# A change to a kernel

A Trainium2 kernel in raw Bass. Each change is traced through the code before it is run; then its result is given, and at the end why.

## The inputs

From the reference program:

~~~python
kernel_name = 'mk_xattn_ffn_d1_seqx_r8_2118c0'
~~~

The reference program's inputs, by name, type and shape:

~~~text
x: float32 [32, 64, 256]
ctx_512: float32 [32, 64, 64]
L0_ffn_router_w: float32 [64, 256]
L0_ffn_gate_up_proj: float32 [64, 128, 256]
L0_ffn_down_proj: float32 [64, 256, 64]
L0_ffn_shared_gate_w: float32 [64, 256]
L0_ffn_shared_up_w: float32 [64, 256]
L0_ffn_shared_down_w: float32 [256, 64]
L0_ffn_shared_expert_gate_w: float32 [1, 256]
~~~

## The kernel

This version passes the check below. Parts that the changes do not touch are left out, as marked.

~~~python
from contextlib import ExitStack
import concourse.bass as bass
from concourse import mybir
F32 = mybir.dt.float32
F32R = mybir.dt.float32r
BF16 = mybir.dt.bfloat16
I32 = mybir.dt.int32
U32 = mybir.dt.uint32
ALU = mybir.AluOpType
ACT = mybir.ActivationFunctionType
AX = mybir.AxisListType.X
P = 128
B, S, C = 32, 64, 256
KS, KD = 64, 64
KV, G, D = 8, 4, 8
T = B * S // P
CH = C // P
E, I, TOPK = 64, 64, 8
N = B * S
EPS = 1e-5
SCALE = float(D) ** -0.5
CAP = P + N
ROW = C + 2 * TOPK
FS = 3 * I + 1
TILES = -(-((N * TOPK + E * (P - 1)) // P) // 4) * 4
BIG = float(1 << 20)
WCH = 4
class Steps:
    def __init__(self, sem, *names):
        self.sem, self.names = sem, names
    def mark(self, ins, name):
        assert name in self.names
        return ins.then_inc(self.sem, 1)
# ... lines 34 to 39 stand in the diff
        for u in range(unroll):
            step(i * unroll + u if u else i * unroll, u)
    for s in range(rounds, rounds + lag):
        step(s, s % unroll)
def hold(eng, passed):
    eng.sem_inc(passed, 1)
def live(s, lag, rounds):
    return not isinstance(s, int) or 0 <= s - lag < rounds
def later(s, n):
    return not isinstance(s, int) or s >= n
RSQRT = ["v", "guess"] + [f"n{i}{c}" for i in range(3) for c in "abc"]
# ... lines 51 to 60 left out
def at(i):
    return bass.ds(i, 1)
def moe_block(nc, x, ctx_, router_w, gate_up, down, sh_gate, sh_up, sh_down, sh_weight, out):
# ... lines 64 to 67 left out
    with ExitStack() as ctx:
        def sb(name, shape, dt=F32):
            return ctx.enter_context(nc.sbuf_tensor(name, shape, dt))
        keep = dict(
            w_gu=sb("w_gu", [P, E, CH, P]),
            w_dn=sb("w_dn", [I, E, C]),
            acc=sb("acc", [P, T, C]),
            w_fs=sb("w_fs", [P, CH, FS]),
            w_sd=sb("w_sd", [I, C]),
            mean=sb("mean", [P, T, 2]),
            rstd=sb("rstd", [P, T]),
            ident=sb("ident", [P, P]),
            kvmask=sb("kvmask", [P, KV]),
            pick=sb("pick", [64, 32, 64], F32R),
            before=sb("before", [P, P], BF16),
            ones=sb("ones", [P, P], BF16),
            iota_e=sb("iota_e", [P, E]),
# ... lines 85 to 90 stand in the diff
        route(nc, keep, lists, ctx_)
        experts(nc, keep, lists, results)
        combine(nc, keep, results, out_tiles)
def prepare(nc, k, lists, x_tiles, router_w, gate_up, down, sh_gate, sh_up, sh_down, sh_weight):
    w_gu, w_dn, acc, w_fs, w_sd = k["w_gu"], k["w_dn"], k["acc"], k["w_fs"], k["w_sd"]
    mean, rstd, ident, kvmask, pick = k["mean"], k["rstd"], k["ident"], k["kvmask"], k["pick"]
    before, ones, iota_e, list_base, dest = k["before"], k["ones"], k["iota_e"], k["list_base"], k["dest"]
    chunks = E // WCH
    with ExitStack() as ctx:
        def sb(name, shape, dt=F32):
            return ctx.enter_context(nc.sbuf_tensor(f"prepare_{name}", shape, dt))
        def sem(name):
            return ctx.enter_context(nc.semaphore(f"prepare_{name}"))
# ... lines 104 to 108 left out
        stats = sb("stats", [P, T, 6])
        sel32 = sb("sel32", [64, 32])
        rs_tmp = sb("rs_tmp", [P, 3, T])
        ps_gu = [ctx.enter_context(nc.psum_tensor(f"prepare_ps_gu{u}", [P, 2, CH, P], F32)) for u in range(2)]
        ps_dn = [ctx.enter_context(nc.psum_tensor(f"prepare_ps_dn{u}", [I, 2, C], F32)) for u in range(2)]
        ps_fs = ctx.enter_context(nc.psum_tensor("prepare_ps_fs", [P, 2, FS], F32))
        ps_sd = ctx.enter_context(nc.psum_tensor("prepare_ps_sd", [I, C], F32))
# ... lines 116 to 119 left out
        passed = sem("passed")
# ... lines 121 to 124 left out
        dve_rs = Steps(sem("dve_rs"), *RSQRT)
# ... lines 126 to 140 left out
            def step(s, u):
                if later(s, 2):
                    pe_chunk.wait(sp, s - 2, "dn1")
                    hold(sp, passed)
                sp.dma_start(gu_in[u][:, :, :], gu_dram[at(s)].rearrange("n f e c -> (n f) e c")
                             ).then_inc(gu_loaded[u], 16)
                for h in range(CH):
                    sp.dma_start(dn_in[u][:, h, :, :],
                                 dn_dram[at(s), h].rearrange("n p e i -> (n p) e i")).then_inc(gu_loaded[u], 16)
# ... lines 150 to 160 left out
            def step(s, u):
                for h in range(2):
                    pe_chunk.wait(act, s, f"gu{h}")
                    act_chunk.mark(nc.scalar.copy(w_gu[:, bass.ds(s * WCH + 2 * h, 2), :, :], ps_gu[h][:, :, :, :]),
                                   f"gu{h}")
# ... lines 166 to 203 left out
            def step(s, u):
                for h in range(2):
                    pe_chunk.wait(dve, s, f"dn{h}")
                    dve_chunk.mark(dve.tensor_copy(w_dn[:, bass.ds(s * WCH + 2 * h, 2), :], ps_dn[h][:, :, :]),
                                   f"dn{h}")
# ... lines 209 to 219 left out
        def _(pool):
# ... lines 221 to 234 left out
            pool.memset(filler[:, C:C + TOPK], -1.0).then_inc(filler_made, 2)
# ... lines 236 to 246 left out
            pool.iota(iota_e[:, :], [[1, E]], base=0, channel_multiplier=0, allow_small_or_imprecise_dtypes=True)
            pool.iota(list_base[:, :], [[CAP, E]], base=P, channel_multiplier=0, allow_small_or_imprecise_dtypes=True)
            pool.iota(dest[:, :, :], [[P * TOPK, T], [1, TOPK]], base=-int(BIG), channel_multiplier=TOPK,
                      allow_small_or_imprecise_dtypes=True)
            pool.memset(k["chosen"][:, 0, :], 0.0)
def route(nc, k, lists, ctx_):
# ... lines 253 to 258 stand in the diff
        def sem(name):
            return ctx.enter_context(nc.semaphore(f"route_{name}"))
        def psum(name, shape):
            return ctx.enter_context(nc.psum_tensor(f"route_{name}", shape, F32))
# ... lines 263 to 268 stand in the diff
        q_hi = [sb(f"q_hi{u}", [P, 2, G, S], F32R) for u in range(2)]
        q_lo = [sb(f"q_lo{u}", [P, 2, G, S], F32R) for u in range(2)]
        negmax = sb("negmax", [P, 2, 4, KV])
        negmax_t = sb("negmax_t", [64, P], F32R)
        probs = [sb(f"probs{b}", [P, 4, G * S]) for b in range(2)]
        rden = sb("rden", [P, 4, KV])
# ... lines 275 to 289 stand in the diff
        silu = sb("silu", [P, I])
        hid = sb("hid", [P, I])
        hid_t = sb("hid_t", [I, P])
        top_e = sb("top_e", [P, TOPK])
# ... lines 294 to 305 stand in the diff
        ps_qb = ps_q[:, :, :].rearrange("p g (b s) -> p b g s", b=2)
        ps_s = [psum(f"ps_s{u}", [P, KV, KS]) for u in range(2)]
        ps_t = psum("ps_t", [P, 4, G * S])
        ps_v = psum("ps_v", [P, 512])
# ... lines 310 to 321 stand in the diff
        shift_made = sem("shift_made")
# ... lines 323 to 349 stand in the diff
        @block.sync
# ... lines 351 to 357 stand in the diff
                sp.dma_start(key_in[u][:, :], ctx_keys[at(s)].rearrange("n p d -> (n p) d")).then_inc(kv_loaded[u], 16)
                for c in range(2):
                    sp.dma_start(val_in[u][c * KS:(c + 1) * KS, :, :],
                                 ctx_vals[at(s)].rearrange("n t b d -> (n t) b d")).then_inc(kv_loaded[u], 16)
# ... lines 362 to 379 stand in the diff
                for c in range(2):
                    rows = slice(c * KS, (c + 1) * KS)
# ... lines 382 to 562 stand in the diff
                for b in range(2):
                    for g in range(2):
                        rows = slice(g * S, (g + 1) * S)
                        o = attn[b * S:(b + 1) * S, :].rearrange("p (v h g d) -> p h v g d", h=2, g=2, d=D)[:, :, :, g, :]
                        r = rden[rows, 2 * b:2 * b + 2, :].rearrange("p h (v o) -> p h v o", o=1)
# ... lines 568 to 640 stand in the diff
                x_t = acc[:, at(s), :].rearrange("p o c -> p (o c)")
# ... lines 642 to 666 stand in the diff
                pool.memset(vals[u][:, :, :, :], 0.0).then_inc(zeroed, 1)
            pool.wait_ge(zeroed, 2)
            for u in range(2):
# ... lines 670 to 684 stand in the diff
def experts(nc, k, lists, results):
    w_gu, w_dn, ident, ones, chosen = k["w_gu"], k["w_dn"], k["ident"], k["ones"], k["chosen"]
    with ExitStack() as ctx:
        def sb(name, shape, dt=F32):
            return ctx.enter_context(nc.sbuf_tensor(f"experts_{name}", shape, dt))
        def sem(name):
            return ctx.enter_context(nc.semaphore(f"experts_{name}"))
        def psum(name, shape):
            return ctx.enter_context(nc.psum_tensor(f"experts_{name}", shape, F32))
        U = 4
        rows = [sb(f"rows{u}", [P, ROW]) for u in range(U)]
        rows_t = [sb(f"rows_t{u}", [P, CH, P]) for u in range(2)]
        silu = [sb(f"silu{u}", [P, I]) for u in range(2)]
        hid = [sb(f"hid{u}", [P, I]) for u in range(2)]
        hid_t = [sb(f"hid_t{u}", [I, P]) for u in range(2)]
        made = [sb(f"made{u}", [P, C]) for u in range(U)]
        junk = sb("junk", [P, U, TOPK])
        goes_f = sb("goes_f", [P, U])
        goes = [sb(f"goes{u}", [P, 1], I32) for u in range(U)]
        ps_t = [psum(f"ps_t{u}", [P, CH, P]) for u in range(2)]
        ps_gu = [psum(f"ps_gu{u}", [P, 2 * I]) for u in range(2)]
        ps_h = [psum(f"ps_h{u}", [I, P]) for u in range(2)]
# ... lines 707 to 725 left out
        where = sb("where", [E, 1])
        where2 = sb("where2", [E, 1])
        where_r = sb("where_r", [E, P])
        trow = sb("trow", [1, TILES])
        passed = sem("passed")
        const = sem("const")
# ... lines 732 to 738 stand in the diff
        act_t = Steps(sem("act_t"), "t")
        pe_gu = Steps(sem("pe_gu"), "gu")
        act_s = Steps(sem("act_s"), "silu")
        dve_h = Steps(sem("dve_h"), "hid")
        pe_h = Steps(sem("pe_h"), "h")
        dve_t = Steps(sem("dve_t"), "h")
        pe_o = Steps(sem("pe_o"), "o")
        act_o = Steps(sem("act_o"), "o")
        dve_to = Steps(sem("dve_to"), "sum", "goes")
        block = ctx.enter_context(nc.Block())
        LAG = 3
# ... lines 750 to 762 left out
            def step(s, u):
                dve_to.wait(pool, s, "goes")
                act_o.wait(pool, s, "o")
                hold(pool, passed)
                pool.indirect_dma_start(
                    out=results, out_offset=bass.IndirectOffsetOnAxis(ap=goes[u][:, 0:1], axis=0),
                    in_=made[u][:, :], in_offset=None, bounds_check=N * TOPK - 1, oob_is_err=False
                ).then_inc(stored[u], 16)
# ... lines 771 to 776 left out
            def step(s, u):
                if later(s, U):
                    pe_t.wait(sp, s - U, "t")
                    hold(sp, passed)
                    dve_to.wait(sp, s - U, "sum")
                    hold(sp, passed)
                r = sp.value_load(tile_row[0:1, at(s)], min_val=0, max_val=E * CAP - P)
                sp.dma_start(rows[u][:, :], lists[bass.ds(r, P), :]).then_inc(loaded[u], 16)
# ... lines 785 to 854 left out
        def _(dve):
            def mk(ins, name):
                dve_tab.mark(ins, name)
                dve_tab.wait(dve, 0, name)
# ... lines 859 to 870 left out
            mk(dve.tensor_tensor(where[:, :], list_start[:, :], cnt[:, :], ALU.add), "where")
            mk(dve.scalar_tensor_tensor(out=where2[:, :], in0=begins[:, :], scalar=float(P), in1=where[:, :],
                                        op0=ALU.mult, op1=ALU.add), "where2")
            mk(dve.tensor_scalar(where_r[:, :], onesf[:, :], where2[:, 0:1], None, ALU.mult), "where_r")
            pe_tab.wait(dve, 0, "expert")
            mk(dve.tensor_copy(tile_exp_f[:, :], ps_o[1][:, 0:TILES]), "exp_f")
            mk(dve.tensor_copy(tile_exp[:, :], tile_exp_f[0:1, :]), "exp")
            mk(dve.tensor_tensor(trow[:, :], ps_o[0][0:1, 0:TILES], iota_j128[:, :], ALU.subtract), "trow")
            mk(dve.tensor_scalar(tile_row[:, :], trow[:, :], 0.0, None, ALU.max), "row")
            def step(s, u):
                if live(s, 0, TILES):
# ... lines 882 to 886 left out
                    dve_to.wait(dve, s, "sum")
# ... lines 888 to 890 left out
                if live(s, 1, TILES):
                    b = (u - 1) % 2
                    act_s.wait(dve, s - 1, "silu")
                    if later(s, 3):
                        pe_h.wait(dve, s - 3, "h")
                    dve_h.mark(dve.tensor_tensor(hid[b][:, :], silu[b][:, :], ps_gu[b][:, I:2 * I], ALU.mult), "hid")
                if live(s, 2, TILES):
                    b = u % 2
                    pe_h.wait(dve, s - 2, "h")
# ... lines 900 to 905 stand in the diff
    with ExitStack() as ctx:
        def sem(name):
            return ctx.enter_context(nc.semaphore(f"combine_{name}"))
        U = 2
        got = [ctx.enter_context(nc.sbuf_tensor(f"got{u}", [P, TOPK, C], F32)) for u in range(U)]
        loaded = [sem(f"loaded{u}") for u in range(U)]
        passed = sem("passed")
        summed = Steps(sem("summed"), *[f"k{j}" for j in range(TOPK)])
# ... lines 914 to 917 left out
        def _(sp):
            def step(s, u):
                if later(s, U):
                    summed.wait(sp, s - U, f"k{TOPK - 1}")
                    hold(sp, passed)
                sp.dma_start(got[u][:, :, :], by_tile[at(s)].rearrange("n p k c -> (n p) k c")).then_inc(loaded[u], 16)
# ... lines 924 to 938 left out
            def step(s, u):
                summed.wait(act, s, f"k{TOPK - 1}")
                hold(act, passed)
                act.dma_start(out_tiles[:, at(s), :], acc[:, at(s), :]).then_inc(stored, 16)
# ... lines 943 to 960 left out
~~~

## The check

Each version is built for the chip and then run in the instruction-level simulator with its race detector on. The run must end, and the outputs must be finite and agree with the reference within bounds. A version can fail by a data race, a semaphore race, a deadlock, NaN or inf, wrong values, a read of memory that it has not written, or a refusal by the build. The simulator fills memory that was never written with NaN and refuses most reads of bytes that still belong to an earlier tile.

## Change 1, to the kernel above

~~~diff
--- before.py
+++ after.py
@@ -34,6 +34,7 @@
     def wait(self, eng, rnd, name):
         eng.wait_ge(self.sem, rnd * len(self.names) + (self.names.index(name) + 1))
 def pipelined(eng, step, rounds, lag, unroll, first):
+    assert first % unroll == 0 and (rounds - first) % unroll == 0
     for s in range(first):
         step(s, s % unroll)
     with eng.Fori(first // unroll, rounds // unroll) as i:
@@ -85,6 +86,7 @@
             list_base=sb("list_base", [P, E]),
             dest=sb("dest", [P, T, TOPK]),
             weights=sb("weights", [P, T, TOPK]),
+            esum=sb("esum", [P, T]),
             chosen=sb("chosen", [P, 2, E], BF16),
         )
         prepare(nc, keep, lists, x_tiles, router_w, gate_up, down, sh_gate, sh_up, sh_down, sh_weight)
@@ -253,6 +255,7 @@
     acc, w_fs, w_sd, mean, rstd, ident = k["acc"], k["w_fs"], k["w_sd"], k["mean"], k["rstd"], k["ident"]
     kvmask, pick, before, ones = k["kvmask"], k["pick"], k["before"], k["ones"]
     iota_e, list_base, dest, weights, chosen = k["iota_e"], k["list_base"], k["dest"], k["weights"], k["chosen"]
+    esum = k["esum"]
     with ExitStack() as ctx:
         def sb(name, shape, dt=F32):
             return ctx.enter_context(nc.sbuf_tensor(f"route_{name}", shape, dt))
@@ -263,6 +266,7 @@
         key_in = [sb(f"key_in{u}", [P, KD]) for u in range(2)]
         val_in = [sb(f"val_in{u}", [P, 2, KD]) for u in range(2)]
         key_hl = sb("key_hl", [P, 2, KD], F32R)
+        key_t = [sb(f"key_t{u}", [P, P]) for u in range(2)]
         keys = [sb(f"keys{u}", [P, 2, KV, KS], F32R) for u in range(2)]
         vals = [sb(f"vals{u}", [P, 2, KV, D + 1]) for u in range(2)]
         q_tok = sb("q_tok", [P, G, 2, KD])
@@ -275,15 +279,15 @@
         attn = sb("attn", [P, C])
         st = sb("st", [P, 6])
         mv = sb("mv", [P, 2])
+        ln_v = sb("ln_v", [P, 1])
         rs2 = sb("rs2", [P, 1])
-        rs_tmp = sb("rs_tmp", [P, 3])
+        shift2 = sb("shift2", [P, 1])
+        eps = sb("eps", [P, 1])
         row = [sb(f"row{u}", [P, ROW]) for u in range(2)]
         h_t = sb("h_t", [P, CH, P])
         lg = sb("lg", [P, FS])
-        top = sb("top", [P, TOPK])
         nlmax = sb("nlmax", [P, 1])
         ex = sb("ex", [P, E])
-        esum = sb("esum", [P, 1])
         eg = sb("eg", [P, I + 1])
         den = sb("den", [P, I + 1])
         sig = sb("sig", [P, I + 1])
@@ -294,12 +298,8 @@
         idx = sb("idx", [P, TOPK], U32)
         marked = sb("marked", [P, E])
         picked = sb("picked", [P, E], BF16)
-        rsum = sb("rsum", [P, 1])
-        top_p = sb("top_p", [P, TOPK])
-        psumk = sb("psumk", [P, 1])
-        rpk = sb("rpk", [P, 1])
         slot = sb("slot", [P, E])
-        junk = sb("junk", [P, TOPK, E])
+        placed = sb("placed", [P, E])
         posf = sb("posf", [P, TOPK])
         pos = [sb(f"pos{u}", [P, TOPK], I32) for u in range(2)]
         ps_q = psum("ps_q", [P, G, P])
@@ -310,12 +310,12 @@
         ps_h = psum("ps_h", [P, 512])
         ps_l = psum("ps_l", [P, 512])
         ps_pv = ps_v[:, 0:4 * KV * (D + 1)].rearrange("p (a v d) -> p a v d", a=4, v=KV)
-        ps_rank = ps_v[:, 288:288 + E]
-        ps_max = ps_v[0:64, 352:352 + P]
-        ps_key = ps_h[:, 0:P]
-        ps_ht = ps_h[:, P:P + C].rearrange("p (c t) -> p c t", c=CH)
-        ps_hid = ps_h[0:I, 384:384 + P]
+        ps_max = ps_v[0:64, 384:384 + P]
+        ps_key = ps_h[:, 384:384 + P]
+        ps_ht = ps_h[:, 0:C].rearrange("p (c t) -> p c t", c=CH)
+        ps_hid = ps_h[0:I, C:C + P]
         ps_lg = ps_l[:, 0:FS]
+        ps_rank = ps_l[:, 0:E]
         ps_sh = ps_l[:, 256:256 + C]
         shift = sb("shift", [P, T])
         passed = sem("passed")
@@ -323,27 +323,30 @@
         zeroed = sem("zeroed")
         kv_loaded = [sem(f"kv_loaded{u}") for u in range(2)]
         scattered = [sem(f"scattered{u}") for u in range(2)]
-        act_q = Steps(sem("act_q"), "tokens", "high")
-        dve_q = Steps(sem("dve_q"), "key_high", "key_low", "low", "keys")
+        act_l = Steps(sem("act_l"), "tokens")
+        dve_l = Steps(sem("dve_l"), "high", "low")
+        pe_q = Steps(sem("pe_q"), "key", "q")
+        act_q = Steps(sem("act_q"), "key", "high")
+        dve_q = Steps(sem("dve_q"), "low", "keys")
         act_v = Steps(sem("act_v"), "vals")
-        pe_q = Steps(sem("pe_q"), "key", "q")
         pe_s = Steps(sem("pe_s"), "s0", "s1", "s2", "s3")
-        dve_s = Steps(sem("dve_s"), "s0", "s1", "s2", "s3", "copy", "high", "low")
+        dve_s = Steps(sem("dve_s"), "s0", "s1", "s2", "s3", "copy")
         pe_m = Steps(sem("pe_m"), "max")
+        dve_m = Steps(sem("dve_m"), "high", "low")
         pe_t = Steps(sem("pe_t"), "t0", "t1")
         act_t = Steps(sem("act_t"), "t0a", "t0b", "t1a", "t1b")
         pe_v = Steps(sem("pe_v"), "v0", "v1")
-        dve_v = Steps(sem("dve_v"), "recip", "attn", "sum", "stats", "mean", "row")
-        dve_rs = Steps(sem("dve_rs"), *RSQRT)
+        dve_v = Steps(sem("dve_v"), "recip", "attn", "sum", "stats", "mean")
+        act_n = Steps(sem("act_n"), "ln", "rstd", "row")
+        dve_n = Steps(sem("dve_n"), "shift")
         pe_h = Steps(sem("pe_h"), "h_t", "logits")
-        act_h = Steps(sem("act_h"), "h_t", "logits", "gates", "gate", "exp")
-        dve_g = Steps(sem("dve_g"), "den", "sig", "silu", "hid", "top", "nlmax")
-        dve_r = Steps(sem("dve_r"), "top_e", "index", "idx", "dest", "marked", "picked", "chosen", "rsum", "p",
-                      "psum", "rpk", "w")
+        act_h = Steps(sem("act_h"), "h_t", "logits", "e_gates", "e_weight", "ln", "sig", "exp")
+        dve_g = Steps(sem("dve_g"), "nlmax", "silu", "hid")
+        dve_r = Steps(sem("dve_r"), "top_e", "marked", "index", "picked", "weights", "idx", "dest", "chosen")
         pe_hid = Steps(sem("pe_hid"), "hid", "rank", "shared")
         act_hid = Steps(sem("act_hid"), "hid")
         dve_sh = Steps(sem("dve_sh"), "shared")
-        dve_p = Steps(sem("dve_p"), "slot", "posf", "pos")
+        dve_p = Steps(sem("dve_p"), "slot", "placed", "posf", "pos")
         block = ctx.enter_context(nc.Block())
         ctx_keys = ctx_.rearrange("(n b) t d -> n (b t) d", b=2)
         ctx_vals = ctx_.rearrange("(n b) t d -> n t b d", b=2)
@@ -351,7 +354,7 @@
         def _(sp):
             def step(s, u):
                 if later(s, 2):
-                    dve_q.wait(sp, s - 2, "key_low")
+                    dve_l.wait(sp, s - 2, "low")
                     hold(sp, passed)
                     act_v.wait(sp, s - 2, "vals")
                     hold(sp, passed)
@@ -362,18 +365,70 @@
             pipelined(sp, step, T, 0, 2, 2)
         def kv_wait(eng, s, u):
             eng.wait_ge(kv_loaded[u], (s - u) * 24 + 48)
+        LAG = 6
         @block.scalar
         def _(act):
-            act.wait_ge(shift_made, 1)
+            act.preload_act_table_set("natural_log_exp_and_others")
+            act.wait_ge(shift_made, 2)
             act.wait_ge(zeroed, 3)
+            def router_a(s):
+                pe_h.wait(act, s, "h_t")
+                act_h.mark(nc.scalar.copy(h_t[:, :, :], ps_ht), "h_t")
+                pe_h.wait(act, s, "logits")
+                if later(s, 1):
+                    dve_r.wait(act, s - 1, "chosen")
+                    dve_sh.wait(act, s - 1, "shared")
+                act_h.mark(nc.scalar.copy(lg[:, :], ps_lg), "logits")
+                act_h.wait(act, s, "logits")
+                act_h.mark(nc.scalar.activation(eg[:, 0:I], lg[:, E:E + I], ACT.Exp, scale=-1.0), "e_gates")
+                act_h.mark(nc.scalar.activation(eg[:, I:I + 1], lg[:, FS - 1:FS], ACT.Exp, scale=-1.0), "e_weight")
+                act_h.wait(act, s, "e_weight")
+                act_h.mark(nc.scalar.activation(den[:, :], eg[:, :], ACT.Ln, bias=1.0), "ln")
+                act_h.wait(act, s, "ln")
+                act_h.mark(nc.scalar.activation(sig[:, :], den[:, :], ACT.Exp, scale=-1.0), "sig")
+            def exps(s, b):
+                pe_t.wait(act, s, f"t{b}")
+                if later(s, 1):
+                    pe_v.wait(act, s - 1, f"v{b}")
+                for h in range(2):
+                    act_t.mark(nc.scalar.activation(probs[b][:, 2 * h:2 * h + 2, :], ps_t[:, 2 * h:2 * h + 2, :],
+                                                    ACT.Exp, scale=SCALE), f"t{b}{'ab'[h]}")
+            def router_b(s, v):
+                dve_g.wait(act, s, "nlmax")
+                act_h.mark(nc.scalar.activation(ex[:, :], lg[:, 0:E], ACT.Exp, bias=nlmax[:, 0:1],
+                                                accum_out=esum[:, at(s)]), "exp")
+            def router_c(s):
+                pe_hid.wait(act, s, "hid")
+                act_hid.mark(nc.scalar.copy(hid_t[:, :], ps_hid), "hid")
+            def prep_key(s, u):
+                pe_q.wait(act, s, "key")
+                if later(s, 2):
+                    dve_q.wait(act, s - 2, "keys")
+                act_q.mark(nc.scalar.copy(key_t[u][:, :], ps_key), "key")
             def prep(s, u):
+                pe_q.wait(act, s, "q")
+                if later(s, 2):
+                    pe_t.wait(act, s - 2, "t1")
+                act_q.mark(nc.scalar.copy(q_hi[u][:, :, :, :], ps_qb), "high")
+            def norm(s, u):
+                dve_v.wait(act, s, "mean")
+                act_n.mark(nc.scalar.activation(ln_v[:, :], mv[:, 1:2], ACT.Ln, bias=eps[:, 0:1]), "ln")
+                act_n.wait(act, s, "ln")
+                act_n.mark(nc.scalar.activation(rs2[:, :], ln_v[:, :], ACT.Exp, scale=-0.5), "rstd")
+                dve_n.wait(act, s, "shift")
+                if later(s, 2):
+                    act.wait_ge(scattered[u], (s - u) * (8 * TOPK))
+                act_n.mark(nc.scalar.activation(row[u][:, 0:C], acc[:, at(s), :].rearrange("p o c -> p (o c)"),
+                                                ACT.Identity, bias=shift2[:, 0:1], scale=rs2[:, 0:1]), "row")
+            def load(s):
                 if later(s, 1):
                     pe_q.wait(act, s - 1, "q")
                 x_t = acc[:, at(s), :].rearrange("p o (v g d) -> p g (o v) d", g=G, d=D)
                 for c in range(2):
                     ins = nc.scalar.activation(q_tok[:, :, c, :].rearrange("p g (v d) -> p g v d", d=D), x_t,
                                                ACT.Identity, bias=shift[:, at(s)], scale=rstd[:, at(s)])
-                act_q.mark(ins, "tokens")
+                act_l.mark(ins, "tokens")
+            def values(s, u):
                 kv_wait(act, s, u)
                 if later(s, 2):
                     pe_v.wait(act, s - 2, "v1")
@@ -382,181 +437,191 @@
                     src = val_in[u][rows, :, :].rearrange("p b (v c d) -> p b v c d", c=2, d=D)[:, :, :, c, :]
                     ins = nc.scalar.copy(vals[u][rows, :, c:KV:2, 0:D], src)
                 act_v.mark(ins, "vals")
-                pe_q.wait(act, s, "q")
-                if later(s, 2):
-                    pe_t.wait(act, s - 2, "t1")
-                act_q.mark(nc.scalar.copy(q_hi[u][:, :, :, :], ps_qb), "high")
-            def attend(s):
-                for b in range(2):
-                    pe_t.wait(act, s, f"t{b}")
-                    if later(s, 1):
-                        pe_v.wait(act, s - 1, f"v{b}")
-                    for h in range(2):
-                        act_t.mark(nc.scalar.activation(probs[b][:, 2 * h:2 * h + 2, :], ps_t[:, 2 * h:2 * h + 2, :],
-                                                        ACT.Exp, scale=SCALE), f"t{b}{'ab'[h]}")
-            def router_a(s):
-                pe_h.wait(act, s, "h_t")
-                act_h.mark(nc.scalar.copy(h_t[:, :, :], ps_ht), "h_t")
-                pe_h.wait(act, s, "logits")
-                if later(s, 1):
-                    dve_r.wait(act, s - 1, "w")
-                act_h.mark(nc.scalar.copy(lg[:, :], ps_lg), "logits")
-                act_h.wait(act, s, "logits")
-                act_h.mark(nc.scalar.activation(eg[:, 0:I], lg[:, E:E + I], ACT.Exp, scale=-1.0), "gates")
-                act_h.mark(nc.scalar.activation(eg[:, I:I + 1], lg[:, FS - 1:FS], ACT.Exp, scale=-1.0), "gate")
-                dve_g.wait(act, s, "nlmax")
-                act_h.mark(nc.scalar.activation(ex[:, :], lg[:, 0:E], ACT.Exp, bias=nlmax[:, 0:1],
-                                                accum_out=esum[:, 0:1]), "exp")
-            def router_b(s):
-                pe_hid.wait(act, s, "hid")
-                act_hid.mark(nc.scalar.copy(hid_t[:, :], ps_hid), "hid")
-            def step(s, u):
-                if live(s, 2, T):
-                    router_a(s - 2)
+            def step(s, u):
+                v = 1 - u
+                if live(s, 1, T):
+                    prep_key(s - 1, v)
+                if live(s, 5, T):
+                    router_a(s - 5)
+                if live(s, 3, T):
+                    exps(s - 3, 0)
+                if live(s, 5, T):
+                    router_b(s - 5, v)
+                if live(s, 3, T):
+                    exps(s - 3, 1)
+                if live(s, 5, T):
+                    router_c(s - 5)
+                if live(s, 1, T):
+                    prep(s - 1, v)
+                if live(s, 4, T):
+                    norm(s - 4, u)
                 if live(s, 0, T):
-                    prep(s, u)
-                if live(s, 2, T):
-                    router_b(s - 2)
+                    load(s)
                 if live(s, 1, T):
-                    attend(s - 1)
-            pipelined(act, step, T, 2, 2, 4)
+                    values(s - 1, v)
+            pipelined(act, step, T, LAG, 2, 8)
         @block.tensor
         def _(pe):
-            def scores(s, u):
-                act_q.wait(pe, s, "high")
-                dve_q.wait(pe, s, "keys")
-                for i in range(4):
-                    b, g2 = i // 2, i % 2
-                    if i >= 2:
-                        dve_s.wait(pe, s, f"s{i - 2}")
-                    elif later(s, 1):
-                        dve_s.wait(pe, s - 1, f"s{i + 2}")
-                    for part, q in ((0, q_hi[u]), (1, q_lo[u])):
-                        mm = pe.matmul(ps_s[i % 2][:, :, :], q[:, b, 2 * g2:2 * g2 + 2, :],
-                                       keys[u][:, b, :, :], start=part == 0, stop=part == 1)
-                    pe_s.mark(mm, f"s{i}")
-            def attend(s, u):
+            def prep_key(s):
+                if later(s, 5):
+                    act_hid.wait(pe, s - 5, "hid")
+                elif later(s, 1):
+                    act_q.wait(pe, s - 1, "key")
+                dve_l.wait(pe, s, "low")
+                pe_q.mark(pe.transpose(ps_key, key_hl[:, :, :].bitcast(F32), ident[:, :]), "key")
+            def maxima(s):
                 dve_s.wait(pe, s, "copy")
                 if later(s, 1):
                     dve_v.wait(pe, s - 1, "attn")
-                    dve_p.wait(pe, s - 1, "slot")
                 hold(pe, passed)
                 pe_m.mark(pe.transpose(ps_max, negmax[:, :, :, :], ident[:, :]), "max")
-                dve_s.wait(pe, s, "low")
-                for b in range(2):
-                    if b == 1:
-                        act_t.wait(pe, s, "t0b")
-                    elif later(s, 1):
-                        act_t.wait(pe, s - 1, "t1b")
+            def prep_q(s):
+                if later(s, 1):
+                    dve_q.wait(pe, s - 1, "low")
+                act_l.wait(pe, s, "tokens")
+                for g in range(G):
+                    mm = pe.transpose(ps_q[:, g, :], q_tok[:, g, :, :], ident[:, :])
+                pe_q.mark(mm, "q")
+            def scores(s, u, i):
+                if i == 0:
+                    act_q.wait(pe, s, "high")
+                    dve_q.wait(pe, s, "keys")
+                b, g2 = i // 2, i % 2
+                if i >= 2:
+                    dve_s.wait(pe, s, f"s{i - 2}")
+                elif later(s, 1):
+                    dve_s.wait(pe, s - 1, f"s{i + 2}")
+                for part, q in ((0, q_hi[u]), (1, q_lo[u])):
+                    mm = pe.matmul(ps_s[i % 2][:, :, :], q[:, b, 2 * g2:2 * g2 + 2, :],
+                                   keys[u][:, b, :, :], start=part == 0, stop=part == 1)
+                pe_s.mark(mm, f"s{i}")
+            def attend(s, u, b):
+                if b == 0:
+                    dve_m.wait(pe, s, "low")
+                if b == 1:
+                    act_t.wait(pe, s, "t0b")
+                elif later(s, 1):
+                    act_t.wait(pe, s - 1, "t1b")
+                for j in range(4):
+                    kj = keys[u][:, b, 2 * j:2 * j + 2, :]
+                    o = ps_t[:, j, :]
+                    pe.matmul(o, kj, q_hi[u][:, b, :, :], start=True, stop=False)
+                    pe.matmul(o, kj, q_lo[u][:, b, :, :], start=False, stop=False)
+                    for g2 in range(2):
+                        c = (2 * b + g2) * KV + 2 * j
+                        mm = pe.matmul(o[:, g2 * P:(g2 + 1) * P], pick[:, c:c + 2, :], negmax_t[:, :],
+                                       start=False, stop=g2 == 1)
+                pe_t.mark(mm, f"t{b}")
+            def weigh(s, u, b):
+                if b == 0:
+                    act_v.wait(pe, s, "vals")
+                act_t.wait(pe, s, f"t{b}b")
+                for g2 in range(2):
                     for j in range(4):
-                        kj = keys[u][:, b, 2 * j:2 * j + 2, :]
-                        o = ps_t[:, j, :]
-                        pe.matmul(o, kj, q_hi[u][:, b, :, :], start=True, stop=False)
-                        pe.matmul(o, kj, q_lo[u][:, b, :, :], start=False, stop=False)
-                        for g2 in range(2):
-                            c = (2 * b + g2) * KV + 2 * j
-                            mm = pe.matmul(o[:, g2 * P:(g2 + 1) * P], pick[:, c:c + 2, :], negmax_t[:, :],
-                                           start=False, stop=g2 == 1)
-                    pe_t.mark(mm, f"t{b}")
-                act_v.wait(pe, s, "vals")
-                for b in range(2):
-                    act_t.wait(pe, s, f"t{b}b")
-                    for g2 in range(2):
-                        for j in range(4):
-                            mm = pe.matmul(ps_pv[:, 2 * b + g2, 2 * j:2 * j + 2, :],
-                                           probs[b][:, j, g2 * P:(g2 + 1) * P], vals[u][:, b, 2 * j:2 * j + 2, :],
-                                           start=True, stop=True)
-                    pe_v.mark(mm, f"v{b}")
+                        mm = pe.matmul(ps_pv[:, 2 * b + g2, 2 * j:2 * j + 2, :],
+                                       probs[b][:, j, g2 * P:(g2 + 1) * P], vals[u][:, b, 2 * j:2 * j + 2, :],
+                                       start=True, stop=True)
+                pe_v.mark(mm, f"v{b}")
             def router_a(s, u):
-                dve_v.wait(pe, s, "row")
+                act_n.wait(pe, s, "row")
                 if later(s, 1):
                     act_hid.wait(pe, s - 1, "hid")
-                    dve_sh.wait(pe, s - 1, "shared")
+                if live(s, -4, T):
+                    act_q.wait(pe, s + 4, "key")
                 for c in range(CH):
                     mm = pe.transpose(ps_ht[:, c, :], row[u][:, c * P:(c + 1) * P], ident[:, :])
                 pe_h.mark(mm, "h_t")
+            def router_b(s, u):
                 act_h.wait(pe, s, "h_t")
+                if later(s, 1):
+                    dve_p.wait(pe, s - 1, "slot")
+                    dve_sh.wait(pe, s - 1, "shared")
                 for c in range(CH):
                     mm = pe.matmul(ps_lg, h_t[:, c, :], w_fs[:, c, :], start=c == 0, stop=c == CH - 1)
                 pe_h.mark(mm, "logits")
-            def router_b(s, u, last):
+            def router_c(s):
                 dve_g.wait(pe, s, "hid")
-                if not last:
-                    dve_q.wait(pe, s + 2, "keys")
                 hold(pe, passed)
                 pe_hid.mark(pe.transpose(ps_hid, hid[:, :], ident[:, :]), "hid")
+            def router_d(s, u):
                 dve_r.wait(pe, s, "picked")
+                act_h.wait(pe, s, "logits")
                 pe.matmul(ps_rank, before[:, :], picked[:, :], start=True, stop=False)
                 pe_hid.mark(pe.matmul(ps_rank, ones[:, :], chosen[:, u, :], start=False, stop=True), "rank")
                 act_hid.wait(pe, s, "hid")
                 pe_hid.mark(pe.matmul(ps_sh, hid_t[:, :], w_sd[:, :], start=True, stop=True), "shared")
             def step(s, u):
+                v = 1 - u
+                if live(s, 1, T):
+                    prep_key(s - 1)
+                    prep_q(s - 1)
                 if live(s, 2, T):
-                    router_a(s - 2, u)
-                if live(s, 1, T):
-                    scores(s - 1, 1 - u)
-                if live(s, 0, T):
-                    pe_q.mark(prep_key(s), "key")
-                    prep_q(s)
+                    scores(s - 2, u, 0)
+                if live(s, 3, T):
+                    maxima(s - 3)
+                if live(s, 5, T):
+                    router_a(s - 5, v)
                 if live(s, 2, T):
-                    router_b(s - 2, u, not live(s, 0, T))
-                if live(s, 1, T):
-                    attend(s - 1, 1 - u)
-            def prep_key(s):
-                if later(s, 1):
-                    dve_q.wait(pe, s - 1, "keys")
-                if later(s, 2):
-                    act_h.wait(pe, s - 2, "h_t")
-                dve_q.wait(pe, s, "key_low")
-                return pe.transpose(ps_key, key_hl[:, :, :].bitcast(F32), ident[:, :])
-            def prep_q(s):
-                if later(s, 1):
-                    dve_q.wait(pe, s - 1, "low")
-                act_q.wait(pe, s, "tokens")
-                for g in range(G):
-                    mm = pe.transpose(ps_q[:, g, :], q_tok[:, g, :, :], ident[:, :])
-                pe_q.mark(mm, "q")
-            pipelined(pe, step, T, 2, 2, 4)
+                    scores(s - 2, u, 1)
+                if live(s, 5, T):
+                    router_b(s - 5, v)
+                if live(s, 3, T):
+                    attend(s - 3, v, 0)
+                if live(s, 2, T):
+                    scores(s - 2, u, 2)
+                if live(s, 3, T):
+                    attend(s - 3, v, 1)
+                if live(s, 2, T):
+                    scores(s - 2, u, 3)
+                if live(s, 5, T):
+                    router_c(s - 5)
+                if live(s, 3, T):
+                    weigh(s - 3, v, 0)
+                    weigh(s - 3, v, 1)
+                if live(s, 5, T):
+                    router_d(s - 5, v)
+            pipelined(pe, step, T, LAG, 2, 8)
         @block.vector
         def _(dve):
+            dve.memset(eps[:, :], EPS).then_inc(shift_made, 1)
             nc.vector.scalar_tensor_tensor(out=shift[:, :], in0=mean[:, :, 0], scalar=-1.0, in1=rstd[:, :],
                                            op0=ALU.mult, op1=ALU.mult).then_inc(shift_made, 1)
-            def prep(s, u):
+            def load(s, u):
                 kv_wait(dve, s, u)
                 if later(s, 1):
                     pe_q.wait(dve, s - 1, "key")
-                dve_q.mark(dve.tensor_copy(key_hl[:, 0, :], key_in[u][:, :]), "key_high")
-                dve_q.wait(dve, s, "key_high")
-                dve_q.mark(dve.tensor_tensor(key_hl[:, 1, :], key_in[u][:, :], key_hl[:, 0, :].bitcast(F32),
-                                             ALU.subtract), "key_low")
-            def prep_b(s, u):
+                dve_l.mark(dve.tensor_copy(key_hl[:, 0, :], key_in[u][:, :]), "high")
+                dve_l.wait(dve, s, "high")
+                dve_l.mark(dve.tensor_tensor(key_hl[:, 1, :], key_in[u][:, :], key_hl[:, 0, :].bitcast(F32),
+                                             ALU.subtract), "low")
+            def prep(s, u):
                 if later(s, 2):
                     pe_t.wait(dve, s - 2, "t1")
                 act_q.wait(dve, s, "high")
                 dve_q.mark(dve.tensor_tensor(q_lo[u][:, :, :, :], ps_qb, q_hi[u][:, :, :, :].bitcast(F32),
                                              ALU.subtract), "low")
-                pe_q.wait(dve, s, "key")
-                src = ps_key.rearrange("p (b o t) -> p b o t", b=2, o=1).broadcast_to([P, 2, KV, KS])
+                act_q.wait(dve, s, "key")
+                src = key_t[u][:, :].rearrange("p (b o t) -> p b o t", b=2, o=1).broadcast_to([P, 2, KV, KS])
                 msk = kvmask[:, :].rearrange("p (a v o) -> p a v o", a=1, o=1).broadcast_to([P, 2, KV, KS])
                 dve_q.mark(dve.tensor_tensor(keys[u][:, :, :, :], src, msk, ALU.mult), "keys")
-            def maxima(s):
-                for i in range(4):
-                    pe_s.wait(dve, s, f"s{i}")
-                    if i == 0 and later(s, 1):
-                        pe_m.wait(dve, s - 1, "max")
-                    dve_s.mark(dve.tensor_reduce(negmax[:, 0, i, :], ps_s[i % 2][:, :, :], AX, ALU.max, negate=True),
-                               f"s{i}")
+            def maximum(s, i):
+                pe_s.wait(dve, s, f"s{i}")
+                if i == 0 and later(s, 1):
+                    pe_m.wait(dve, s - 1, "max")
+                dve_s.mark(dve.tensor_reduce(negmax[:, 0, i, :], ps_s[i % 2][:, :, :], AX, ALU.max, negate=True),
+                           f"s{i}")
+            def maxima_copy(s):
                 dve_s.wait(dve, s, "s3")
                 dve_s.mark(dve.tensor_copy(negmax[:, 1, :, :], negmax[:, 0, :, :]), "copy")
-            def spread_maxima(s):
+            def maxima_split(s):
                 pe_m.wait(dve, s, "max")
                 if later(s, 1):
                     pe_t.wait(dve, s - 1, "t1")
-                dve_s.mark(dve.tensor_copy(negmax_t[:, :], ps_max), "high")
-                dve_s.wait(dve, s, "high")
-                dve_s.mark(dve.tensor_tensor(negmax_t[32:64, :], ps_max[32:64, :], negmax_t[32:64, :].bitcast(F32),
+                dve_m.mark(dve.tensor_copy(negmax_t[:, :], ps_max), "high")
+                dve_m.wait(dve, s, "high")
+                dve_m.mark(dve.tensor_tensor(negmax_t[32:64, :], ps_max[32:64, :], negmax_t[32:64, :].bitcast(F32),
                                              ALU.subtract), "low")
-            def attend(s, u):
+            def divide(s):
                 pe_v.wait(dve, s, "v1")
                 dve_v.mark(dve.reciprocal(rden[:, :, :], ps_pv[:, :, :, D]), "recip")
                 dve_v.wait(dve, s, "recip")
@@ -568,73 +633,65 @@
                         ins = dve.tensor_tensor(o, ps_pv[rows, 2 * b:2 * b + 2, :, 0:D],
                                                 r.broadcast_to([S, 2, KV, D]), ALU.mult)
                 dve_v.mark(ins, "attn")
+            def residual(s):
+                x_t = acc[:, at(s), :].rearrange("p o c -> p (o c)")
+                act_l.wait(dve, s, "tokens")
                 dve_v.wait(dve, s, "attn")
+                dve_v.mark(dve.tensor_tensor(x_t, x_t, attn[:, :], ALU.add), "sum")
+            def norm(s, part):
                 x_t = acc[:, at(s), :].rearrange("p o c -> p (o c)")
-                act_q.wait(dve, s, "tokens")
-                dve_v.mark(dve.tensor_tensor(x_t, x_t, attn[:, :], ALU.add), "sum")
-                dve_v.wait(dve, s, "sum")
-                hold(dve, passed)
-                dve_v.mark(dve.bn_stats(st[:, :], x_t), "stats")
-                dve_v.wait(dve, s, "stats")
-                hold(dve, passed)
-                dve_v.mark(dve.bn_aggr(mv[:, :], st[:, :]), "mean")
-                if later(s, 2):
-                    dve.wait_ge(scattered[u], (s - u) * (8 * TOPK))
-                dve_v.wait(dve, s, "mean")
-                rsqrt(dve, dve_rs, s, rs2[:, :], mv[:, 1:2], rs_tmp[:, 0:1], rs_tmp[:, 1:2], rs_tmp[:, 2:3])
-                dve_v.mark(dve.tensor_scalar(row[u][:, 0:C], x_t, mv[:, 0:1], rs2[:, 0:1], ALU.subtract, ALU.mult),
-                           "row")
+                if part == 0:
+                    dve_v.wait(dve, s, "sum")
+                    hold(dve, passed)
+                    dve_v.mark(dve.bn_stats(st[:, :], x_t), "stats")
+                elif part == 1:
+                    dve_v.wait(dve, s, "stats")
+                    if later(s, 1):
+                        act_n.wait(dve, s - 1, "rstd")
+                    hold(dve, passed)
+                    dve_v.mark(dve.bn_aggr(mv[:, :], st[:, :]), "mean")
+                else:
+                    act_n.wait(dve, s, "rstd")
+                    if later(s, 1):
+                        act_n.wait(dve, s - 1, "row")
+                    dve_n.mark(dve.scalar_tensor_tensor(out=shift2[:, :], in0=mv[:, 0:1], scalar=-1.0, in1=rs2[:, :],
+                                                        op0=ALU.mult, op1=ALU.mult), "shift")
             def gates(s):
                 act_h.wait(dve, s, "logits")
-                act_h.wait(dve, s, "gate")
-                dve_g.mark(dve.tensor_scalar(den[:, :], eg[:, :], 1.0, None, ALU.add), "den")
-                dve_g.wait(dve, s, "den")
-                dve_g.mark(dve.reciprocal(sig[:, :], den[:, :]), "sig")
-                dve_g.wait(dve, s, "sig")
+                dve_g.mark(dve.tensor_reduce(nlmax[:, :], lg[:, 0:E], AX, ALU.max, negate=True), "nlmax")
+                act_h.wait(dve, s, "sig")
                 dve_g.mark(dve.tensor_tensor(silu[:, :], lg[:, E:E + I], sig[:, 0:I], ALU.mult), "silu")
+            def hidden(s):
                 dve_g.wait(dve, s, "silu")
                 dve_g.mark(dve.tensor_tensor(hid[:, :], silu[:, :], lg[:, E + I:E + 2 * I], ALU.mult), "hid")
-                dve_g.mark(dve.max(top[:, :], lg[:, 0:E]), "top")
-                dve_g.wait(dve, s, "top")
-                dve_g.mark(dve.tensor_scalar(nlmax[:, :], top[:, 0:1], -1.0, None, ALU.mult), "nlmax")
             def choose(s, u):
                 act_h.wait(dve, s, "exp")
                 hold(dve, passed)
                 dve_r.mark(dve.max(top_e[:, :], ex[:, :]), "top_e")
                 dve_r.wait(dve, s, "top_e")
                 hold(dve, passed)
+                dve_r.mark(dve.match_replace(marked[:, :], top_e[:, :], ex[:, :], -1.0), "marked")
                 dve_r.mark(dve.max_index(idx[:, :], top_e[:, :], ex[:, :]), "index")
-                dve_r.wait(dve, s, "index")
-                dve_r.mark(dve.tensor_copy(row[u][:, C:C + TOPK], idx[:, :]), "idx")
-                dve_r.mark(dve.tensor_copy(row[u][:, C + TOPK:ROW], dest[:, at(s), :].rearrange("p o k -> p (o k)")),
-                           "dest")
-                dve_r.mark(dve.match_replace(marked[:, :], top_e[:, :], ex[:, :], -1.0), "marked")
                 dve_r.wait(dve, s, "marked")
                 if later(s, 1):
                     pe_hid.wait(dve, s - 1, "rank")
                 dve_r.mark(dve.tensor_scalar(picked[:, :], marked[:, :], 0.0, None, ALU.is_lt), "picked")
-                dve_r.wait(dve, s, "picked")
+                dve_r.mark(dve.tensor_copy(weights[:, at(s), :].rearrange("p o k -> p (o k)"), top_e[:, :]), "weights")
+                dve_r.mark(dve.tensor_copy(row[u][:, C:C + TOPK], idx[:, :]), "idx")
+                dve_r.mark(dve.tensor_copy(row[u][:, C + TOPK:ROW], dest[:, at(s), :].rearrange("p o k -> p (o k)")),
+                           "dest")
                 dve_r.mark(dve.tensor_tensor(chosen[:, 1 - u, :], chosen[:, u, :], picked[:, :], ALU.add), "chosen")
-                dve_r.mark(dve.reciprocal(rsum[:, :], esum[:, :]), "rsum")
-                dve_r.wait(dve, s, "rsum")
-                dve_r.mark(dve.tensor_scalar(top_p[:, :], top_e[:, :], rsum[:, 0:1], None, ALU.mult), "p")
-                dve_r.wait(dve, s, "p")
-                dve_r.mark(dve.tensor_reduce(psumk[:, :], top_p[:, :], AX, ALU.add), "psum")
-                dve_r.wait(dve, s, "psum")
-                dve_r.mark(dve.reciprocal(rpk[:, :], psumk[:, :]), "rpk")
-                dve_r.wait(dve, s, "rpk")
-                dve_r.mark(dve.tensor_scalar(weights[:, at(s), :].rearrange("p o k -> p (o k)"), top_p[:, :],
-                                             rpk[:, 0:1], None, ALU.mult), "w")
             def places(s, u):
-                pe_hid.wait(dve, s, "rank")
+                pe_hid.wait(dve, s, "shared")
                 dve_p.mark(dve.tensor_tensor(slot[:, :], ps_rank, list_base[:, :], ALU.add), "slot")
                 dve_p.wait(dve, s, "slot")
-                for j in range(TOPK):
-                    ins = dve.scalar_tensor_tensor(out=junk[:, j, :], in0=iota_e[:, :],
-                                                   scalar=row[u][:, C + j:C + j + 1], in1=slot[:, :],
-                                                   op0=ALU.is_equal, op1=ALU.mult, accum_out=posf[:, j:j + 1])
-                dve_p.mark(ins, "posf")
+                dve_p.mark(dve.tensor_tensor(placed[:, :], slot[:, :], picked[:, :], ALU.mult), "placed")
+                dve_p.wait(dve, s, "placed")
+                hold(dve, passed)
+                dve_p.mark(dve.max(posf[:, :], placed[:, :]), "posf")
                 dve_p.wait(dve, s, "posf")
+                if later(s, 2):
+                    dve.wait_ge(scattered[u], (s - u) * (8 * TOPK))
                 dve_p.mark(dve.tensor_copy(pos[u][:, :], posf[:, :]), "pos")
             def shared(s):
                 pe_hid.wait(dve, s, "shared")
@@ -642,25 +699,44 @@
                 dve_sh.mark(dve.scalar_tensor_tensor(out=x_t, in0=ps_sh, scalar=sig[:, I:I + 1], in1=x_t,
                                                      op0=ALU.mult, op1=ALU.add), "shared")
             def step(s, u):
+                v = 1 - u
+                if live(s, 6, T):
+                    shared(s - 6)
+                if live(s, 4, T):
+                    divide(s - 4)
+                if live(s, 3, T):
+                    maxima_split(s - 3)
+                if live(s, 2, T):
+                    maximum(s - 2, 0)
+                if live(s, 4, T):
+                    residual(s - 4)
+                if live(s, 2, T):
+                    maximum(s - 2, 1)
+                if live(s, 4, T):
+                    norm(s - 4, 0)
+                if live(s, 5, T):
+                    gates(s - 5)
+                if live(s, 2, T):
+                    maximum(s - 2, 2)
+                if live(s, 4, T):
+                    norm(s - 4, 1)
+                if live(s, 5, T):
+                    hidden(s - 5)
+                if live(s, 2, T):
+                    maximum(s - 2, 3)
+                if live(s, 5, T):
+                    choose(s - 5, v)
+                if live(s, 2, T):
+                    maxima_copy(s - 2)
+                if live(s, 1, T):
+                    prep(s - 1, v)
+                if live(s, 4, T):
+                    norm(s - 4, 2)
+                if live(s, 5, T):
+                    places(s - 5, v)
                 if live(s, 0, T):
-                    prep(s, u)
-                if live(s, 2, T):
-                    gates(s - 2)
-                if live(s, 1, T):
-                    maxima(s - 1)
-                if live(s, 2, T):
-                    choose(s - 2, u)
-                if live(s, 0, T):
-                    prep_b(s, u)
-                if live(s, 2, T):
-                    places(s - 2, u)
-                if live(s, 1, T):
-                    spread_maxima(s - 1)
-                if live(s, 2, T):
-                    shared(s - 2)
-                if live(s, 1, T):
-                    attend(s - 1, 1 - u)
-            pipelined(dve, step, T, 2, 2, 4)
+                    load(s, u)
+            pipelined(dve, step, T, LAG, 2, 8)
         @block.gpsimd
         def _(pool):
             for u in range(2):
@@ -670,15 +746,13 @@
                 for c in range(2):
                     ins = pool.memset(vals[u][c * KS:(c + 1) * KS, :, c:KV:2, D:D + 1], 1.0)
             ins.then_inc(zeroed, 1)
-            def scatter(s, u):
+            def step(s, u):
                 dve_p.wait(pool, s, "pos")
                 hold(pool, passed)
                 for j in range(TOPK):
                     pool.indirect_dma_start(
                         out=lists, out_offset=bass.IndirectOffsetOnAxis(ap=pos[u][:, j:j + 1], axis=0),
                         in_=row[u][:, :], in_offset=None).then_inc(scattered[u], 16)
-            def step(s, u):
-                scatter(s, u)
             pipelined(pool, step, T, 0, 2, 2)
             for u in range(2):
                 pool.wait_ge(scattered[u], T // 2 * TOPK * 16)
@@ -732,7 +806,8 @@
         const_chain = sem("const_chain")
         pe_tab = Steps(sem("pe_tab"), "count", "ends", "row", "expert")
         dve_tab = Steps(sem("dve_tab"), "count", "fits", "tiles", "tiles_b", "ends", "begins", "ended", "own",
-                        "where", "where2", "where_r", "exp_f", "exp", "trow", "row")
+                        "where", "where2", "where_r", "exp_f", "exp", "trow", "row", "recip", "probs", "total",
+                        "recip2", "weights")
         loaded = [sem(f"loaded{u}") for u in range(U)]
         stored = [sem(f"stored{u}") for u in range(U)]
         pe_t = Steps(sem("pe_t"), "t")
@@ -900,6 +975,14 @@
                     if later(s, 4):
                         pe_o.wait(dve, s - 4, "o")
                     dve_t.mark(dve.tensor_copy(hid_t[b][:, :], ps_h[b][:, :]), "h")
+            weights, total = k["weights"], k["esum"]
+            def over(v):
+                return v[:, :].rearrange("p (t o) -> p t o", o=1).broadcast_to([P, T, TOPK])
+            mk(dve.reciprocal(total[:, :], total[:, :]), "recip")
+            mk(dve.tensor_tensor(weights[:, :, :], weights[:, :, :], over(total), ALU.mult), "probs")
+            mk(dve.tensor_reduce(total[:, :], weights[:, :, :], AX, ALU.add), "total")
+            mk(dve.reciprocal(total[:, :], total[:, :]), "recip2")
+            mk(dve.tensor_tensor(weights[:, :, :], weights[:, :, :], over(total), ALU.mult), "weights")
             pipelined(dve, step, TILES, LAG, U, 2 * U)
 def combine(nc, k, results, out_tiles):
     acc, weights = k["acc"], k["weights"]
~~~

### Trace

**1. Hunks, in order.**
- `pipelined` gains an assert on `first` and `rounds`.
- `esum` becomes [P,T] and moves to `keep`.
- `route` adds `key_t`, `ln_v`, `shift2`, `eps`, `placed`. It drops `top`, `junk`, `rs_tmp` and the weight temporaries.
- PSUM: `ps_max` goes to ps_v 384:512. In ps_h, `ps_ht` is 0:256, `ps_hid` 256:384 and `ps_key` 384:512. `ps_rank` moves to ps_l 0:64.
- Semaphores are split into `act_l, dve_l, dve_m, act_n, dve_n`.
- ACT, PE and DVE steps are re-cut to lag 6, first 8. rsqrt and sigmoid become Ln/Exp on ACT.
- `choose` is reordered, and `places` uses `max` over `placed`.
- Pool scatter is inlined. `experts` normalises the weights with five `mk` instructions.

**2. Loop shape.** T=16, so steps 0-7 are unrolled, Fori(4,8) covers 8-15, and the tail is 16-21. The assert sees 8%2=0 and (16-8)%2=0. In `experts`, 24512//128=191 rounds up to TILES=192, and (192-8)%4=0. Tile s-5 has parity v and tile s-4 has parity u, as passed. Step 21 runs `shared(15)`, the last piece.

**3. Bank ps_h.** Its only reader is ACT.
- PE `prep_key(t)` for t=1..4 waits for key(t-1).
- At t=5 it waits for `act_hid` of tile 0, which ACT issues in step 5 after key(4). ACT is strict FIFO, so key(4) is covered.
- `router_a(t)` waits for hid(t-1) and key(t+4). For tile 11 that is key 15, which exists. Tile 12 skips it through `live(s, -4, T)`.
- `router_c` comes after PE waited for `h_t`.

No PE write meets an ACT read.

**4. Banks ps_v and ps_l.** `maxima(t)` waits for attn(t-1), so the DVE reads of `ps_pv` are over. `attend` waits for `dve_m` low before `weigh` writes the bank. In ps_l, `router_b` waits for slot(t-1) and shared(t-1). Rank waits for act "logits". `places` now waits for "shared", so PE has finished with the bank while DVE reads it. The route banks total 1+2+2+1+1+1=8.

**5. Does a middle trip, s=10, deadlock?**
- DVE: shared(4), divide(6), then split(7), which needs PE maxima(7). That needs only attn(6).
- PE: key 9, q 9, scores(8,0), maxima 7, then router_a(5), which needs ACT key 9, ACT's first act. Next come scores 1, router_b(5) and attend(7,0).
- ACT: logits 5 through sig 5, then exps(7,0). DVE gates(5) needs sig 5, already issued before the exps. ACT exp 5 needs nlmax.
- PE scores 2, attend(7,1) and scores 3 need s0, t0b and s1, all available.
- DVE choose(5) precedes prep(9). prep(9) needs ACT high 9, which follows hid 5, and PE `router_c` needs DVE hid 5, given earlier.
- ACT norm(6) waits for shift 6, issued by DVE norm part 2 after rstd 6.
- places(5) waits for PE router_d(5).

Every wait points to work already reachable. In the tail, pieces only disappear.

**6. Reuse between engines.**
- `mv`: part 1 waits for rstd(t-1).
- `rs2`: ACT row(t-1) waited for shift(t-1).
- `shift2`: DVE waits for row(t-1).
- `row[u]`: ACT waits for `scattered[u]` at (s-u)*64. For tile 2 that is 128 = 8*16, all of tile 0. The DVE tail columns follow through row, h_t and exp.
- `pos[u]` has its own scattered wait.
- `lg`, `ex`, `sig`: ACT waits for chosen(t-1) and shared(t-1).
- `key_t[u]`: ACT waits for keys(t-2).

These close.

**7. Values.** Could the sorted positions mismatch the experts? `placed` is slot*picked, below 64*2176=139264, exact in fp32. `max` lists the eight positions by descending expert instead of by probability. Each scatter sends the same complete `row[u]`, with all eight ids and dests, so order over j does not matter. `weights` keeps the k order of `top_e`. In `experts`, e/esum divided by its own sum equals the old formula. The new `mk` names are appended, so older counts stand. `chosen[:,0]` is zeroed for tile 0.

**8. Space, operands.** `key_t` adds 1024 bytes and `placed` 256. `junk` alone returned 2048. Exp and Ln share the named table set. `placed` reads two SBUF tensors. The printed lines do not show whether the builder accepts the literal `bias=1.0`.

**9. Same-engine chains on ACT and DVE.** Removed blocks took waits with them. ACT keeps logits, e_weight, ln, and the norm ln. rstd reaches row through shift. DVE keeps high, s3, recip, attn, sum, stats, silu, top_e, marked, slot, placed and posf. `choose` previously had a wait for "index" before the copy of `idx`, and a wait for "picked" before "chosen". Both are gone.

**10. Is the `idx` read ordered?** For tile 0, dve_r counts are top_e 1, marked 2, index 3, picked 4, weights 5, idx 6, dest 7, chosen 8. `dve.max_index(idx...)` raises the count to 3. The only later DVE wait is `dve_r.wait(dve, s, "marked")`, for 2. The rank wait concerns tile s-1. Then picked, weights, and `tensor_copy(row[u][:, C:C + TOPK], idx[:, :])` reads `idx` with no wait reaching 3. For tile 7 the counts are 59 for index and 58 waited for, the same gap.

**11. Is `picked` ordered before "chosen"?** `picked` is written at count 4. "chosen" reads it after weights, idx and dest, with no wait reaching 4. The later `placed` read is covered by the slot wait; "chosen" is not.

**12. Does distance close these?** The Trainium skill's VectorE page says the DRAIN does not make a same-engine read-after-write safe, and reports that one intervening DVE op removed the stale read on silicon. Two ops separate index from its reader and three separate picked, so the silicon value would likely be right. A race detector looks for an ordering edge, and none is written. Elsewhere even separated pairs carry waits: marked to picked across index, and the pool memset pair through `zeroed`. Whether the detector credits distance is not printed.

**13. Weighing.** Banks, cyclic waits, reuse and values close. What remains is the `idx` write and read, met first at tile 0, then `picked` to "chosen". Both occur on every schedule. A data race report is expected, with correct values as the alternative if in-order distance is accepted.

Verdict before the run: it fails with a data race (chance of passing: 35 in 100).

### Result

The version failed with a data race.

~~~text
RaceCondition: Single-core race (core 0)
READ(route_idx) without proper synchronization with prior op WRITE(route_idx) which is DVE instruction #146, but this READ is only synchronized with DVE instructions through #145.
Prior Instruction I-2421 : DVE MaxIndex out=[dt.uint32@route_idx_set:[[8, 128], [1, 8]]] in=[dt.float32@route_top_e_set:[[8, 128], [1, 8]], dt.float32@route_ex_set:[[64, 128], [1, 64]]]  update:S[route_dve_r]++1
Current Instruction I-2425 : DVE TensorCopy out=[dt.float32@route_row0_set+256:[[272, 128], [1, 8]]] in=[dt.uint32@route_idx_set:[[8, 128], [1, 8]]]  update:S[route_dve_r]++1
~~~

## Trying a fix

Step 10 found the reported fault: DVE MaxIndex #146 writes `route_idx`, while the TensorCopy is ordered only through #145, "marked". Step 11 found its twin, `picked` to "chosen". One wait for "picked", count 4, placed before both readers, covers both.

~~~diff
--- before.py
+++ after.py
@@ -677,4 +677,5 @@
                     pe_hid.wait(dve, s - 1, "rank")
                 dve_r.mark(dve.tensor_scalar(picked[:, :], marked[:, :], 0.0, None, ALU.is_lt), "picked")
+                dve_r.wait(dve, s, "picked")
                 dve_r.mark(dve.tensor_copy(weights[:, at(s), :].rearrange("p o k -> p (o k)"), top_e[:, :]), "weights")
                 dve_r.mark(dve.tensor_copy(row[u][:, C:C + TOPK], idx[:, :]), "idx")
~~~

The wait requires 8s + 4 on `dve_r`, just after the fourth mark of the tile, so it orders "index" and `picked` before the copy of `idx` and before "chosen". It waits only on earlier DVE instructions, so it adds no cycle, count or storage. The other printed same-engine chains on ACT and DVE carry waits, directly or through another engine. The remaining risk is a later fault, in the weight normalisation or a bank, that the first report hid. Chance of passing: 84 in 100.

The patched version passed the check.

The run confirms that one wait for "picked" gives both readers a real edge, a cure in the simulator; the patched version was not run on a chip. The wait also holds the "weights" and "dest" copies behind `picked`, which neither reads. The same wait placed between "weights" and "idx" would cover both pairs and leave "weights" free; that placement was not run. No run tested the "chosen" pair alone.

## Why change 1 failed

The message fits the rule: a same-engine read on DVE needs a wait that covers the write, directly or through another engine, or an explicit drain, and distance does not count. Before the change, `dve_r.wait(dve, s, "index")` and `dve_r.wait(dve, s, "picked")` protected these readers.

On the chip (not run), the Trainium skill's VectorE page reports that the semaphore or one intervening DVE op each removed the stale read, so likely only the checker objects; this is a measurement, not a guarantee.

The trace in hindsight. The verdict was right, and step 10 decided it. Step 11 named the second gap, which the report did not reach; the patched version orders that pair too.

Step 5 is false in "needs only attn(6)": `maxima` also has `dve_s.wait(pe, s, "copy")`, and PE must first pass key 9, q 9 and scores(8,0). Copy 7 is given by DVE in step 9, so the conclusion of no deadlock stands.

Step 12 left open whether the detector credits distance; the message settles that it does not. Step 8 left open whether `bias=1.0` is accepted; the patched version passed, so it is.

To carry over. When independent DVE instructions are interleaved into a dependent chain and waits are dropped, compare the semaphore count each reader has waited for with the count its producer raises. Instructions in between may hide the stale read on the chip but give this race detector no ordering.
